# A change to a kernel

A Trainium2 kernel in raw Bass. Each change is traced through the code before it is run; then its result is given, and at the end why.

## The inputs

From the reference program:

~~~python
kernel_name = 'mk_xattn_seq_d2_seqx_r4_08a0d3'
~~~

The reference program's inputs, by name, type and shape:

~~~text
x: float32 [16, 512, 256]
ctx_768: float32 [16, 64, 192]
L0_xattn_Wqkv: float32 [256, 768]
L0_xattn_Wproj_sa: float32 [256, 256]
L0_xattn_bproj_sa: float32 [256]
L0_xattn_g1: float32 [256]
L0_xattn_b1: float32 [256]
L0_xattn_Wq_ca: float32 [256, 256]
L0_xattn_Wkv_ca: float32 [192, 512]
L0_xattn_Wproj_ca: float32 [256, 256]
L0_xattn_bproj_ca: float32 [256]
L0_xattn_g2: float32 [256]
L0_xattn_b2: float32 [256]
L0_xattn_Wff1: float32 [256, 1024]
L0_xattn_bff1: float32 [1024]
L0_xattn_Wff2: float32 [1024, 256]
L0_xattn_bff2: float32 [256]
L0_xattn_g3: float32 [256]
L0_xattn_b3: float32 [256]
L1_xattn_W_proj: float32 [192, 256]
L1_xattn_b_proj: float32 [256]
L1_xattn_g_state: float32 [256]
L1_xattn_beta_state: float32 [256]
L1_xattn_g_input: float32 [256]
L1_xattn_beta_input: float32 [256]
L1_xattn_g_out: float32 [256]
L1_xattn_beta_out: float32 [256]
L1_xattn_W_u: float32 [512, 256]
L1_xattn_b_u: float32 [256]
L1_xattn_W_r: float32 [512, 256]
L1_xattn_b_r: float32 [256]
L1_xattn_W_n: float32 [512, 256]
L1_xattn_b_n: float32 [256]
~~~

## The kernel

This version passes the check below. Parts that the changes do not touch are left out, as marked.

~~~python
import concourse.bass as bass
from concourse import mybir
from contextlib import ExitStack
def build(nc, x, ctx_768, l0_wqkv, l0_wproj_sa, l0_bproj_sa, l0_g1, l0_b1, l0_wq_ca, l0_wkv_ca, l0_wproj_ca,
          l0_bproj_ca, l0_g2, l0_b2, l0_wff1, l0_bff1, l0_wff2, l0_bff2, l0_g3, l0_b3, l1_w_proj, l1_b_proj,
          l1_g_state, l1_beta_state, l1_g_input, l1_beta_input, l1_g_out, l1_beta_out, l1_w_u, l1_b_u, l1_w_r,
          l1_b_r, l1_w_n, l1_b_n, out):
    f32 = mybir.dt.float32
    f32r = mybir.dt.float32r
    bf16 = mybir.dt.bfloat16
    ALU = mybir.AluOpType
    ACT = mybir.ActivationFunctionType
    AX = mybir.AxisListType
    B, T, D = x.shape
    C, DC = ctx_768.shape[1:]
    DFF = l0_wff1.shape[1]
    P = 128
    H = 16
    DH = D // H
    NT = T // P
    NF = D // P
    NFF = DFF // P
    NC = 2
    CK = [P, DC - P]
    HG = 4
    NG = H // HG
    NP = H // 2
    QW = 32
    EPS = 1e-5
    ATT_SCALE = float(DH) ** -0.5
    ROUTE_SCALE = float(D) ** -0.5
    MASKED = -1e30
    SA_K = 3 * DH
    SA_KM = SA_K + 2
    CA_K = 6 * DH
    CA_KM = CA_K + 4
    es = ExitStack()
    with es:
        def sb(name, shape, dt=f32):
            return es.enter_context(nc.sbuf_tensor(name, shape, dt))
        def sb_over(name, shape, dt, name2, shape2, dt2):
            with nc.sbuf_tensor(name, shape, dt) as first:
# ... lines 43 to 45 left out
        wproj_sa = sb("wproj_sa", [P, NG // 2, D])
        wproj_ca = sb("wproj_ca", [P, NG // 2, D])
# ... lines 48 to 51 left out
        wff2_hi = sb("wff2_hi", [P, NFF, D], f32r)
        wff2_lo = sb("wff2_lo", [P, NFF, D], f32r)
        wtok = sb("wtok", [P, NC, D])
        w_u = sb("w_u", [P, 2 * NF, D])
        w_r = sb("w_r", [P, 2 * NF, D])
        w_n = sb("w_n", [P, 2 * NF, D])
        COLS = ["g1", "b1", "g2", "b2", "g3", "b3", "g_state", "beta_state", "g_input", "beta_input",
                "btok", "b_u", "b_r", "b_n"]
        cols_dram = [l0_g1, l0_b1, l0_g2, l0_b2, l0_g3, l0_b3, l1_g_state, l1_beta_state, l1_g_input,
                     l1_beta_input, l1_b_proj, l1_b_u, l1_b_r, l1_b_n]
        cols = sb("cols", [P, len(COLS), NF])
        bff1 = sb("bff1", [P, NFF])
        half_bias = sb("half_bias", [P, 2, NF])
        bproj_sa_row = sb("bproj_sa_row", [P, D])
        bproj_ca_row = sb("bproj_ca_row", [P, D])
        bff2_row = sb("bff2_row", [P, D])
        btok_row = sb("btok_row", [P, D])
        gout_row = sb("gout_row", [P, D])
        bout_row = sb("bout_row", [P, D])
# ... lines 71 to 79 stand in the diff
        NORMS = ("ln1", "ln2", "ln3", "psn", "inn", "fin")
        stats_of = sb("stats", [P, len(NORMS), NT, 6])
        mv_of = sb("mv", [P, len(NORMS), NT, 2])
        ve_of = sb("ve", [P, len(NORMS), NT])
        rstd_of = sb("rstd", [P, len(NORMS), NT])
        xh = sb("xh", [P, NT, D])
        x_ln = xh
        hT_a = sb("hT_a", [P, NF, T])
        hidden_sb = hT_a
        psnT = hT_a
        hT = sb("hT", [P, NF, T])
        h3_parts, weighed_sb = sb_over("h3_parts", [P, 2, NF, T], f32r, "weighed_sb", [P, 2, 2, T], f32)
        h3_hi, h3_lo = h3_parts[:, 0], h3_parts[:, 1]
        parts = sb("parts", [P, 2, NF, T], f32r)
        part_hi, part_lo = parts[:, 0, :, :], parts[:, 1, :, :]
        att2T = part_hi.bitcast(f32)
        q_st = sb("q_st", [P, NP, T], f32r)
# ... lines 97 to 103 stand in the diff
        nmT = sb("nmT", [2 * H, T], f32r)
        gT_hi, probs = sb_over("gT_hi", [P, NFF, T], f32r, "probs", [P, 2, HG, T], f32)
        ff_f32 = probs[:, :, :, :].rearrange("p w f t -> p w (f t)")
        turned, packed = weighed_sb[:, 0], weighed_sb[:, 1]
        inv = sb("inv", [P, T // QW])
        attT = sb("attT", [P, NG // 2, T])
        ctx_sb = sb("ctx_sb", [P, DC])
        ctxT = sb("ctxT", [P, NC, P])
        k2_hi = sb("k2_hi", [P, NF, C], f32r)
        k2_lo = sb("k2_lo", [P, NF, C], f32r)
        k2_st = sb("k2_st", [P, NP, 2 * C], f32r)
        v_ca = sb("v_ca", [P, NP, 2 * QW])
        tokT = sb("tokT", [P, NF, C])
        tok = sb("tok", [P, D])
        rmax = sb("rmax", [P, 2 * NT])
        rden = sb("rden", [P, 2 * NT])
        route = turned[:, 0, 0:NT * C].rearrange("p (t c) -> p t c", c=C)
        routeT = turned[:, 0, NT * C:NT * C + 2 * P].rearrange("p (i c) -> p i c", c=P)
        gates = sb("gates", [P, 4, NF, T])
# ... lines 123 to 126 left out
        d_q = nc.dram_tensor("d_q", [2, D, T], f32, kind="Internal").ap()
        d_k = nc.dram_tensor("d_k", [2, D, T], f32, kind="Internal").ap()
        d_q2 = nc.dram_tensor("d_q2", [2, D, T], f32, kind="Internal").ap()
        d_k2 = nc.dram_tensor("d_k2", [2, D, C], f32, kind="Internal").ap()
        bank = [es.enter_context(nc.psum_tensor(f"bank{k}", [P, 512], f32)) for k in range(3)]
        acc = [es.enter_context(nc.psum_tensor("acc0", [P, 512], f32))]
        wide = [es.enter_context(nc.psum_tensor(f"wide{k}", [P, 2, 512], f32)) for k in range(2)]
        MAX_UNITS = []
        for qb in range(NT):
            per = T // ((qb + 1) * P)
            MAX_UNITS += [(qb, h, per) for h in range(0, H, 2 * per)]
        ST_UNITS = [(g, kb, pr) for g in range(NG) for kb in range(NT) for pr in range(2)]
# ... lines 139 to 141 left out
        NS = NG * NT
        NMAX = len(MAX_UNITS)
        def attend(lo, hi):
            steps = []
            for st in range(lo, hi):
                steps += [("A", "st", st)] if st < NS else []
                steps += [("A", "pv", st - 1)] if st else []
                if st and st % NT == 0:
                    steps += [("A", "norm", st // NT - 1)]
# ... lines 151 to 164 left out
        at = 0
# ... lines 166 to 172 left out
        for text, more in (("Bpsn_stat BxT", 2), ("Broute", 2), ("Bpsn_norm", 1), ("BpsnT", 1), ("BrouteT", 1),
                           ("Brouted Bra.0 Binn_stat", 1), ("Bra.1 Binn_norm", 1), ("BinnT Aload_x", 1), ("Brb.0", 1),
                           ("Brb.1", 1), ("Bu.0", 1), ("Bu.1", 1)):
# ... lines 176 to 185 left out
        PER, S = {}, {}
        def sem(name, per):
            PER[name] = per
            S[name] = es.enter_context(nc.semaphore(name))
        def n(name, b, c):
            j, off = b
            assert off * PER[name] + c > 0, "a wait for nothing"
            return j * PER[name] + (off * PER[name] + c)
        for ln in NORMS:
            sem(f"{ln}_var", NT + 1)
            sem(f"{ln}_rstd", 1)
            sem(f"{ln}_norm", NT)
        for name, per in [
            ("x_in", 16), ("x_res_in", 16), ("ctx_in", 32),
            ("h1", NF), ("h2", NF), ("h3", NF), ("psn_done", NF), ("inn_done", NF), ("xT_done", NF),
            ("q_hi_done", NF), ("k_hi_done", NF), ("q_lo_done", NF), ("k_lo_done", NF),
            ("q_hi_out", 16 * NF), ("q_lo_out", 16 * NF), ("k_hi_out", 16 * NF), ("k_lo_out", 16 * NF),
            ("q2_hi_out", 16 * NF), ("q2_lo_out", 16 * NF), ("k2_hi_out", 16), ("k2_lo_out", 16),
            ("q_stacked", 16 * 6), ("k_stacked", 16 * 6), ("q2_stacked", 16 * 6), ("k2_stacked", 16 * 12),
            ("v_done", 2), ("ctxT_done", 1), ("k2_hi_done", 1), ("k2_lo_done", 1), ("v2_done", 2),
# ... lines 206 to 212 stand in the diff
            ("exp2_done", NP // 2), ("pv2_turned", NG), ("sum2_inv", NG), ("pv2_divided", NG),
            ("att2_done", NG // 2), ("x2_done", 2),
            ("x_biased", 1), ("x1b_done", 1), ("x2b_done", 1), ("h3_hi_done", NF), ("h3_lo_done", NF),
            ("gelu_done", NFF), ("gelu_hi", NFF), ("gelu_lo", NFF), ("x3_done", NT),
            ("rmax_done", 1), ("rbias_done", 1), ("rexp_done", NT), ("rtotal_done", 1), ("rden_done", 1),
            ("routeT_done", 1), ("routed_done", NT), ("tr_done", NF), ("tu_done", NF), ("rp_done", NF),
            ("cand_done", NF), ("diff_done", NF), ("step_done", NF), ("new_done", NF), ("gained", 1),
            ("y_done", 1),
        ]:
            sem(name, per)
        sem("y_stored", 16)
        sem("y_left", 1)
        BANK_OF = {
            "ln1T": [(("ln1T", f), ("h1", f + 1)) for f in range(NF)],
            "q": [(("q", f), ("q_lo_done", f + 1)) for f in range(NF)],
            "k": [(("k", f), ("k_lo_done", f + 1)) for f in range(NF)],
            "negm": [(("negmT", 0), ("nmT_done", 1))],
            "ctxT": [(("ctxT", 0), ("ctxT_done", 1))],
# ... lines 231 to 244 left out
            "new": [(("new", i), ("fin_norm", 2 * i + 2)) for i in range(2)],
        }
        for g in range(NG):
# ... lines 248 to 259 left out
        ACC_OF = {("pv", NT * g): [(("pv", g), ("pv_turned", g + 1))] for g in range(NG)}
        ACC_OF["ra", 0] = [(("r", 0), ("tr_done", 1))]
        WIDE_OF = {("max", u): [(("max", u), ("max_done", u + 1))] for u in range(len(MAX_UNITS))}
        WIDE_OF.update({("st", st): [(("st", u), ("exp_done", u + 1)) for u in (2 * st, 2 * st + 1)]
                        for st in range(NS)})
        WIDE_OF.update({("max2", t): [(("max2", t), ("max2_done", t + 1))] for t in range(NT)})
        WIDE_OF.update({("st2", u): [(("st2", u), ("exp2_done", u + 1))] for u in range(NP // 2)})
        BY_STEPS = {("pv", g): ("pv_used", NT * (g + 1)) for g in range(NG)}
# ... lines 268 to 270 left out
        for ring, tiles, of in (("bank", bank, BANK_OF), ("acc", acc, ACC_OF), ("wide", wide, WIDE_OF)):
# ... lines 272 to 321 left out
        def outs_batch(now, b, use):
            if use == "q2":
                return now.batch("P"), 0
            if use == "q":
                return (now.batch("B"), 1) if now.phase not in ("fill0", "fill1") else (None, 0)
            return b, 1
        def run(eng, now, steps):
            for phase, (_, order) in PHASES.items():
                now.phase = phase
                if phase == "loop":
                    for now.j in range(B - 3):
                        for stage, name, i in order:
                            if name in steps:
                                steps[name](now.batch(stage), i)
                    now.j = 0
                else:
                    for stage, name, i in order:
                        if name in steps:
                            steps[name](now.batch(stage), i)
# ... lines 341 to 350 stand in the diff
        x_v = x.rearrange("b (t p) d -> b p t d", p=P)
        out_v = out.rearrange("b (t p) d -> b p t d", p=P)
        @block.sync
        def _(sp):
            loads = {first_in: 0, w_in: 0}
            def load(dst, src, arrived=w_in):
                loads[arrived] += 16
                sp.dma_start(dst, src).then_inc(arrived, 16)
            load(wqkv[:, :, :], l0_wqkv.rearrange("(f p) n -> p f n", p=P), first_in)
            sp.dma_start(x_ln[:, :, :], x_v[0]).then_inc(S["x_in"], 16)
            with nc.allow_non_contiguous_dma(reason="vectors over features, once"):
                for i, v in enumerate(cols_dram):
                    load(cols[:, i, :], v.rearrange("(f p) -> p f", p=P), first_in)
                load(bff1[:, :], l0_bff1.rearrange("(f p) -> p f", p=P), first_in)
            assert loads[first_in] == N_FIRST
            def load_rest(b, _):
                if now.phase != "fill0":
                    return
                for row, v in ((bproj_sa_row, l0_bproj_sa), (bproj_ca_row, l0_bproj_ca), (bff2_row, l0_bff2),
# ... lines 370 to 379 left out
                for dst, w in ((wproj_sa, l0_wproj_sa), (wproj_ca, l0_wproj_ca)):
                    wv = w.rearrange("(q e j d) n -> e j d q n", e=2, j=HG, d=DH)
                    for j in range(HG):
                        for e in range(2):
                            row = j * QW + e * DH
                            load(dst[row:row + DH, :, :], wv[e, j])
# ... lines 386 to 400 left out
            def load_x(b, _):
# ... lines 402 to 404 left out
                sp.dma_start(xs[:, :, :], x_v[b[0] + b[1]]).then_inc(S["x_res_in"], 16)
# ... lines 406 to 412 left out
            def stack(b, name, dram, slots, dst, base_odd):
                for p in range(2):
# ... lines 415 to 417 left out
                    src = dram[p].rearrange("(m e d) t -> e d m t", e=2, d=DH)
                    for slot in range(3):
                        if slots[slot] == p:
                            for e in range(2):
                                row = e * base_odd + slot
                                sp.dma_start(dst[row:row + 3 * DH - slot:3, :, :].bitcast(f32), src[e])\
# ... lines 424 to 426 left out
            def stack_a(b, _):
                if now.phase != "fill0":
                    sp.wait_ge(S["exp_done"], n("exp_done", b, 0))
                stack(b, "q", d_q, Q_SLOTS, q_st, P // 2)
                stack(b, "k", d_k, K_SLOTS, k_st, P // 2)
# ... lines 432 to 436 left out
            def stack_k2(b, _):
                for p, part in enumerate(("hi", "lo")):
                    out_sem = f"k2_{part}_out"
                    sp.wait_ge(S[out_sem], n(out_sem, b, 16))
                    src = d_k2[p].rearrange("(m e d) c -> e d m c", e=2, d=DH)
                    for slot, of in enumerate((1, 0, 0)):
                        if of == p:
                            for e in range(2):
                                row = e * 3 * DH + slot
                                for half in range(2):
                                    heads = slice(4 * half, 4 * half + 4)
                                    sp.dma_start(k2_st[row:row + 3 * DH - slot:3, heads, e * C:e * C + C].bitcast(f32),
                                                 src[e][:, heads, :]).then_inc(S["k2_stacked"], 16)
            def maxima(b, ready, done, dst, row_of):
                sp.wait_ge(S[ready], n(ready, b, 1))
                for part in range(4):
                    row = row_of(part)
                    sp.dma_start(dst[row:row + 1, :, :].bitcast(f32), nmT[part * NP:part * NP + NP, :].bitcast(f32))\
                      .then_inc(S[done], 16)
            run(sp, now, {
                "load_p": load_p, "load_ctx": load_ctx, "load_x": load_x, "load_rest": load_rest,
                "q": lambda b, _: parts_out(b, "q", d_q),
                "k": lambda b, _: parts_out(b, "k", d_k),
                "q2": lambda b, _: parts_out(b, "q2", d_q2),
                "stack": stack_a, "k2": k2_out, "k2_stack": stack_k2,
                "stack2": lambda b, _: stack(b, "q2", d_q2, Q_SLOTS, q2_st, 3 * DH),
                "negm": lambda b, _: maxima(b, "nmT_done", "max_stacked", q_st, lambda p: p // 2 * 64 + SA_K + p % 2),
                "negm2": lambda b, _: maxima(b, "nmT2_done", "max2_stacked", q2_st, lambda p: CA_K + p),
# ... lines 465 to 482 stand in the diff
                k = NORMS.index(ln)
                def step(b, _):
                    pool.wait_ge(S[f"{ln}_var"], n(f"{ln}_var", b, NT + 1))
                    pool.tensor_tensor(rstd_of[:, k, :], ve_of[:, k, :], neg_half[:, :], ALU.pow)\
                        .then_inc(S[f"{ln}_rstd"], 1)
                return step
            def bias(tile, row, ready, count, done):
                def step(b, _):
                    pool.wait_ge(S[ready], n(ready, b, count))
                    for t in range(NT):
                        last = pool.tensor_tensor(tile[:, t, :], tile[:, t, :], row[:, :], ALU.add)
                    last.then_inc(S[done], 1)
                return step
            def finish(b, _):
                pool.wait_ge(S["fin_norm"], n("fin_norm", b, NT))
                for t in range(NT):
                    last = pool.tensor_tensor(y_sb[:, t, :], y_sb[:, t, :], gout_row[:, :], ALU.mult)
                last.then_inc(S["gained"], 1)
                pool.wait_ge(S["gained"], n("gained", b, 1))
                for t in range(NT):
                    last = pool.tensor_tensor(y_sb[:, t, :], y_sb[:, t, :], bout_row[:, :], ALU.add)
                last.then_inc(S["y_done"], 1)
                pool.wait_ge(S["y_done"], n("y_done", b, 1))
# ... lines 506 to 515 stand in the diff
            act.wait_ge(first_in, N_FIRST)
            act.wait_ge(consts_dve, N_CONST_DVE)
            act.wait_ge(consts, N_CONST)
            now = Now()
            def turned(use, dst, done, gain, bias):
                def step(b, _):
                    for f in range(NF):
                        ps = full(act, now, (use, f))
                        act.activation(dst[:, f, :], ps[:, :], ACT.Identity, scale=col(gain, f), bias=col(bias, f))\
                           .then_inc(S[done], 1)
                return step
            def turned_high(b, _):
                for f in range(NF):
                    ps = full(act, now, ("ln3T", f))
                    for dst, done in ((hT, "h3"), (h3_hi, "h3_hi_done")):
                        act.activation(dst[:, f, :], ps[:, :], ACT.Identity, scale=col("g3", f), bias=col("b3", f))\
                           .then_inc(S[done], 1)
            def high(use, before):
                def step(b, _):
                    for f in range(NF):
                        ps = full(act, now, (use, f))
                        ob, own = outs_batch(now, b, use)
                        if ob is not None and f == 0:
                            act.wait_ge(S[f"{before}_lo_done"], n(f"{before}_lo_done", ob, own * NF))
                            act.wait_ge(S[f"{before}_hi_out"], n(f"{before}_hi_out", ob, own * 16 * NF))
                        act.activation(part_hi[:, f, :], ps[:, :], ACT.Copy).then_inc(S[f"{use}_hi_done"], 1)
                return step
# ... lines 543 to 549 stand in the diff
                ps = full(act, now, ("ctxT", 0))
                act.activation(ctxT[:, 0, :], ps[:, 0:P], ACT.Copy)
                act.activation(ctxT[0:CK[1], 1, :], ps[0:CK[1], P:2 * P], ACT.Copy).then_inc(S["ctxT_done"], 1)
            def keys2_high(b, _):
                ps = full(act, now, ("k2", 0))
                act.activation(k2_hi[:, :, :], ps[:, 0:NF * C].rearrange("p (f c) -> p f c", f=NF), ACT.Copy)\
                   .then_inc(S["k2_hi_done"], 1)
            def values2(b, _):
                ps = full(act, now, ("v2", 0))
                for e in range(2):
                    rows = slice(e * C, e * C + C)
                    act.activation(v_ca[rows, :, e * QW:e * QW + DH],
                                   ps[rows, 0:D].rearrange("p (t e d) -> p e t d", e=2, d=DH)[:, e], ACT.Copy)\
                       .then_inc(S["v2_done"], 1)
            def tokens_turned(b, _):
                ps = full(act, now, ("tokT", 0))
                for f in range(NF):
                    act.activation(tokT[:, f, :], ps[:, f * C:f * C + C], ACT.Identity, bias=col("btok", f))\
                       .then_inc(S["tokT_done"], 1)
            def maxima(use, done):
                def step(b, _):
                    ps = full(act, now, (use, 0))
                    act.activation(nmT[:, :], ps[0:2 * H, :], ACT.Copy).then_inc(S[done], 1)
                return step
            def exps(b, st):
                kb = st % NT
                if st == 0 and now.phase == "fill1":
                    act.wait_ge(prepared, N_PREPARED)
                for pr in range(2):
                    ps = full(act, now, ("st", 2 * st + pr))
                    if st >= 2:
                        act.wait_ge(S["pv_used"], n("pv_used", b, st - 1))
                    act.activation(probs[:, st % 2, 2 * pr:2 * pr + 2, kb * P:T], ps[:, :, 0:T - kb * P], ACT.Exp,
                                   scale=ATT_SCALE).then_inc(S["exp_done"], 1)
# ... lines 584 to 589 left out
            def gelu(b, f):
# ... lines 591 to 593 left out
                act.activation(hidden_sb[:, f % 2, :], ps[:, :], ACT.Gelu, bias=bff1[:, f:f + 1])\
                   .then_inc(S["gelu_done"], 1)
                act.activation(gT_hi[:, f, :], ps[:, :], ACT.Gelu, bias=bff1[:, f:f + 1]).then_inc(S["gelu_hi"], 1)
# ... lines 597 to 600 left out
            def route_exps(b, _):
                ps = full(act, now, ("route", 0))
                act.wait_ge(S["rbias_done"], n("rbias_done", b, 1))
                for t in range(NT):
                    act.activation(route[:, t, :], ps[:, t * C:t * C + C], ACT.Exp, bias=rmax[:, NT + t:NT + t + 1],
# ... lines 606 to 610 left out
            def gate(i, use, dst, done):
                def step(b, f):
                    ps = full(act, now, (use, f))
                    act.activation(dst[:, f, :], ps[:, :], ACT.Tanh, scale=0.5, bias=half_bias[:, i, f:f + 1])\
                       .then_inc(S[done], 1)
                return step
            def candidate(b, f):
                ps = full(act, now, ("n", f))
                act.activation(cand[:, f, :], ps[:, :], ACT.Tanh, bias=col("b_n", f)).then_inc(S["cand_done"], 1)
            run(act, now, {
                "ln1T": turned("ln1T", hT_a, "h1", "g1", "b1"),
                "q": high("q", "q2"), "k": high("k", "q"), "q2": high("q2", "k"),
                "v": values, "ctxT": ctx_turned, "k2": keys2_high, "v2": values2, "tokT": tokens_turned,
                "ln2T": turned("ln2T", hT, "h2", "g2", "b2"),
                "ln3T": turned_high,
                "psnT": turned("psnT", psnT, "psn_done", "g_state", "beta_state"),
                "innT": turned("innT", hT, "inn_done", "g_input", "beta_input"),
                "negm": maxima("negmT", "nmT_done"), "negm2": maxima("negm2T", "nmT2_done"),
                "st": exps, "st2": exps2,
                "ff1": gelu, "xT": state_turned, "route": route_exps, "routeT": route_turned,
                "rb": gate(0, "r", t_r, "tr_done"), "u": gate(1, "u", t_u, "tu_done"), "n": candidate,
            })
        @block.vector
        def _(dve):
            dve.memset(k_st[:, :, :].bitcast(f32), 1.0).then_inc(consts_dve, 1)
            dve.memset(k2_st[:, :, :].bitcast(f32), 0.0).then_inc(consts_dve, 1)
            dve.wait_ge(consts_dve, 2)
            dve.memset(k2_st[CA_K:CA_K + 2, :, 0:C].bitcast(f32), 1.0).then_inc(consts_dve, 1)
            dve.memset(k2_st[CA_K:CA_KM, :, C:2 * C].bitcast(f32), 1.0).then_inc(consts_dve, 1)
# ... lines 640 to 646 stand in the diff
            dve.tensor_scalar(half_bias[:, 0, :], cols[:, COLS.index("b_r"), :], 0.5, None, ALU.mult)\
               .then_inc(consts_dve, 1)
            dve.tensor_scalar(half_bias[:, 1, :], cols[:, COLS.index("b_u"), :], 0.5, None, ALU.mult)\
               .then_inc(consts_dve, 1)
            now = Now()
            def new_state(t):
                _, k, _, _ = PLACE[now.phase, ("new", t // 2)]
                return bank[k][:, (t % 2) * D:(t % 2) * D + D]
            def stat(ln, src, ready=None):
                k = NORMS.index(ln)
                stats, mv, ve = stats_of[:, k], mv_of[:, k], ve_of[:, k]
                def step(b, _):
                    if ready is not None:
                        dve.wait_ge(S[ready[0]], n(ready[0], b, ready[1]))
                    for t in range(NT):
                        if ln == "fin" and t % 2 == 0:
                            full(dve, now, ("new", t // 2))
                        dve.bn_stats(stats[:, t, :], src(t))
# ... lines 665 to 699 left out
            def maximum(b, u):
                qb, h, per = MAX_UNITS[u]
                w = (qb + 1) * P
                ps = full(dve, now, ("max", u))
                dve.tensor_reduce(negm[:, qb, h:h + 2 * per].rearrange("p (m e) -> p e m", e=2),
                                  ps[:, :, 0:per * w].rearrange("p a (h w) -> p a h w", w=w), AX.X, ALU.max,
# ... lines 706 to 721 left out
            def normalise(use, turned, packed, att, names):
                blocked, inverted, divided, done = names
                blocks = turned.rearrange("p (t r) -> p t r", r=QW)
                pairs = packed.rearrange("p (t e r) -> p e t r", e=2, r=DH)
                def step(b, g):
# ... lines 727 to 731 left out
                    dve.reciprocal(inv[:, :], blocks[:, :, DH]).then_inc(S[inverted], 1)
# ... lines 733 to 735 left out
                    dve.tensor_tensor(pairs[:, g % 2], blocks[:, :, 0:DH],
                                      inv[:, :].unsqueeze(2).to_broadcast([P, T // QW, DH]), ALU.mult)\
# ... lines 738 to 744 left out
            def residual(use, src, biased, done):
                def step(b, i):
# ... lines 747 to 749 left out
                    dve.tensor_tensor(xs[:, 2 * i:2 * i + 2, :], ps[:, :].rearrange("p (t d) -> p t d", t=2),
                                      src[:, 2 * i:2 * i + 2, :], ALU.add).then_inc(S[done], 1)
                return step
            def hidden_residual(b, t):
                if t == 0:
                    dve.wait_ge(S["x2b_done"], n("x2b_done", b, 1))
                ps = full(dve, now, ("ff2", t))
                dve.tensor_tensor(xs[:, t, :], ps[:, 0:D], xs[:, t, :], ALU.add).then_inc(S["x3_done"], 1)
# ... lines 758 to 811 left out
            run(dve, now, {
                "ln1_stat": stat("ln1", of(x_ln), ("x_in", 16)), "ln1_norm": norm("ln1", of(x_ln), x_ln),
                "ln2_stat": stat("ln2", of(xs), ("x1_done", 2)), "ln2_norm": norm("ln2", of(xs), xh),
                "ln3_stat": stat("ln3", of(xs), ("x2_done", 2)), "ln3_norm": norm("ln3", of(xs), xh),
                "psn_stat": stat("psn", of(xs), ("x3_done", NT)), "psn_norm": norm("psn", of(xs), xh),
                "inn_stat": stat("inn", of(routed), ("routed_done", NT)), "inn_norm": norm("inn", of(routed), xh),
                "fin_stat": stat("fin", new_state), "fin_norm": norm("fin", new_state, y_sb),
                "q": low("q", "q2_lo_out"), "k": low("k", "q_lo_out"), "q2": low("q2", "k_lo_out"),
                "k2": keys2_low, "tok": tokens, "max": maximum, "max2": maximum2,
                "split_max": split_max(negm, "max_done", len(MAX_UNITS), "nm_hi_done", "nm_lo_done"),
                "negm2": split_max(negm2, "max2_done", NT, "nm2_hi_done", "nm2_lo_done"),
                "norm": normalise("pv", turned[:, 0, :], packed[:, 0, :], attT,
                                  ("pv_turned", "sum_inv", "pv_divided", "att_done")),
                "norm2": normalise("pv2", turned[:, 1, :], packed[:, 1, :], att2T,
                                   ("pv2_turned", "sum2_inv", "pv2_divided", "att2_done")),
                "proj": residual("proj", xs, "x_biased", "x1_done"),
                "prepare": prepare, "ln3T": h3_low, "ff1": hidden_low,
                "proj2": residual("proj2", xs, "x1b_done", "x2_done"), "ff2": hidden_residual,
                "route": route_max, "routeT": route_sum, "routed": routed_norm, "rb": reset, "n": update,
            })
        @block.tensor
# ... lines 833 to 838 stand in the diff
                def step(b, _):
                    for f in range(NF):
                        ps = free(pe, now, b, (use, f))
                        for t in range(NT):
                            if f == 0:
                                pe.wait_ge(S[ready], n(ready, b, t + 1))
                            last = pe.transpose(ps[:, t * P:t * P + P], src[:, t, f * P:f * P + P], ident[:, :])
                        last.then_inc(filled(now, (use, f)), 1)
                return step
            def project_T(use, w, at, rhs, ready):
                def step(b, _):
                    for f in range(NF):
                        ps = free(pe, now, b, (use, f))
                        for kt in range(NF):
                            pe.wait_ge(S[ready], n(ready, b, kt + 1))
                            last = pe.matmul(ps[:, :], w[:, kt, at + f * P:at + f * P + P], rhs[:, kt, :],
                                             start=(kt == 0), stop=(kt == NF - 1))
                        last.then_inc(filled(now, (use, f)), 1)
                return step
# ... lines 858 to 864 left out
            def ctx_turn(b, _):
                ps = free(pe, now, b, ("ctxT", 0))
                pe.wait_ge(S["ctx_in"], n("ctx_in", b, 32))
                for c in range(NC):
                    last = pe.transpose(ps[0:CK[c], c * P:c * P + P], ctx_sb[:, c * P:c * P + CK[c]], ident[:, :])
# ... lines 870 to 878 left out
                    last.then_inc(filled(now, (use, 0)), 1)
                return step
            def ctx_rows(use, w, at):
                def step(b, _):
                    ps = free(pe, now, b, (use, 0))
                    for c in range(NC):
                        last = pe.matmul(ps[:, 0:D], ctxT[0:CK[c], c, :], w[0:CK[c], c, at:at + D],
                                         start=(c == 0), stop=(c == NC - 1))
                    last.then_inc(filled(now, (use, 0)), 1)
                return step
            def scores(b, u):
                if u == 0:
                    pe.wait_ge(S["q_stacked"], n("q_stacked", b, PER["q_stacked"]))
                    pe.wait_ge(S["k_stacked"], n("k_stacked", b, PER["k_stacked"]))
                qb, h0, per = MAX_UNITS[u]
                w = (qb + 1) * P
                ps = free(pe, now, b, ("max", u))
                for i in range(2 * per):
# ... lines 897 to 906 stand in the diff
                    pe.wait_ge(S["q2_stacked"], n("q2_stacked", b, PER["q2_stacked"]))
                    pe.wait_ge(S["k2_stacked"], n("k2_stacked", b, PER["k2_stacked"]))
                ps = free(pe, now, b, ("max2", t))
                for m in range(NP):
                    at = (m % 4) * 2 * C
                    last = pe.matmul(ps[:, m // 4, at:at + 2 * C], q2_st[0:CA_K, m, t * P:t * P + P],
                                     k2_st[0:CA_K, m, :], start=True, stop=True)
                last.then_inc(filled(now, ("max2", t)), 1)
            def turn_max(use, ready):
                def step(b, _):
                    ps = free(pe, now, b, (use, 0))
                    pe.wait_ge(S[ready], n(ready, b, 1))
                    for t in range(NT):
                        last = pe.transpose(ps[0:2 * H, t * P:t * P + P],
                                            nm2[:, t, :, :].bitcast(f32).rearrange("p a h -> p (a h)"), ident[:, :])
                    last.then_inc(filled(now, (use, 0)), 1)
                return step
            def scores_T(b, st):
                g, kb = st // NT, st % NT
                if st == 0:
                    pe.wait_ge(S["max_stacked"], n("max_stacked", b, 64))
                for pr in range(2):
                    u = 2 * st + pr
# ... lines 930 to 948 stand in the diff
                if u == 0:
                    pe.wait_ge(S["max2_stacked"], n("max2_stacked", b, 64))
                ps = free(pe, now, b, ("st2", u))
                for i in range(2):
                    last = pe.matmul(ps[:, i, :], k2_st[0:CA_KM, 2 * u + i, :], q2_st[0:CA_KM, 2 * u + i, :],
                                     start=True, stop=True)
                last.then_inc(filled(now, ("st2", u)), 1)
            def weigh2(b, g):
                if g == 0:
                    pe.wait_ge(S["v2_done"], n("v2_done", b, 2))
                ps = free(pe, now, b, ("pv2", g))
                pe.wait_ge(S["exp2_done"], n("exp2_done", b, g + 1))
                for i in range(2):
                    last = pe.matmul(ps[i * 2 * QW:i * 2 * QW + 2 * QW, :], v_ca[:, 2 * g + i, :],
                                     probs2[:, 2 * g + i, :], start=True, stop=True)
                last.then_inc(filled(now, ("pv2", g)), 1)
            def project_out(use, w, src, done):
                def step(b, i):
                    ps = free(pe, now, b, (use, i))
                    for t in (2 * i, 2 * i + 1):
                        for q in range(NG // 2):
                            if t == 0:
                                pe.wait_ge(S[done], n(done, b, q + 1))
                            last = pe.matmul(ps[:, (t % 2) * D:(t % 2) * D + D], src[:, q, t * P:t * P + P],
                                             w[:, q, :], start=(q == 0), stop=(q == NG // 2 - 1))
                    last.then_inc(filled(now, (use, i)), 1)
                return step
            def hidden(b, f):
                ps = free(pe, now, b, ("ff1", f))
                first = True
                for kt in range(NF):
                    cols_f = slice(f * P, f * P + P)
# ... lines 981 to 991 left out
            def hidden_out(b, t):
                ps = free(pe, now, b, ("ff2", t))
                tokens = slice(t * P, t * P + P)
# ... lines 995 to 1004 left out
            def prepare(b, _):
                if now.phase == "fill0":
                    pe.wait_ge(w_in, N_LOAD)
                    pe.wait_ge(prepared, N_PREPARED)
# ... lines 1009 to 1017 left out
            def route_turn(b, _):
                ps = free(pe, now, b, ("routeT", 0))
                pe.wait_ge(S["rexp_done"], n("rexp_done", b, NT))
                for i in range(2):
                    last = pe.transpose(ps[:, i * P:i * P + P],
                                        turned[:, 0, 2 * i * C:2 * i * C + 2 * C], ident[:, :])
                last.then_inc(filled(now, ("routeT", 0)), 1)
            def route_tokens(b, _):
                pe.wait_ge(S["routeT_done"], n("routeT_done", b, 1))
                pe.wait_ge(S["tok_done"], n("tok_done", b, 1))
                for i in range(2):
                    ps = free(pe, now, b, ("routed", i))
                    rows = slice(i * C, i * C + C)
                    for t in (i, i + 2):
                        last = pe.matmul(ps[:, (t // 2) * D:(t // 2) * D + D], routeT[rows, t // 2, :], tok[rows, :],
# ... lines 1033 to 1047 left out
            def new_turn(b, _):
                for i in range(2):
# ... lines 1050 to 1052 left out
                    for t in (2 * i, 2 * i + 1):
                        for f in range(NF):
                            at = (t % 2) * D + f * P
                            last = pe.transpose(ps[:, at:at + P], cand[:, f, t * P:t * P + P], ident[:, :])
                    last.then_inc(filled(now, ("new", i)), 1)
            run(pe, now, {
                "ln1T": turn("ln1T", x_ln, "ln1_norm"), "ln2T": turn("ln2T", xh, "ln2_norm"),
                "ln3T": turn("ln3T", xh, "ln3_norm"), "psnT": turn("psnT", xh, "psn_norm"),
                "innT": turn("innT", xh, "inn_norm"), "xT": turn("xT", xs, "x3_done"),
# ... lines 1062 to 1066 left out
                "negm2": turn_max("negm2T", "nm2_lo_done"), "st": scores_T, "pv": weigh, "st2": scores2_T,
# ... lines 1068 to 1070 left out
                "prepare": prepare, "ff1": hidden, "ff2": hidden_out, "route": route_scores, "routeT": route_turn,
# ... lines 1072 to 1099 left out
~~~

## The check

Each version is built for the chip and then run in the instruction-level simulator with its race detector on. The run must end, and the outputs must be finite and agree with the reference within bounds. A version can fail by a data race, a semaphore race, a deadlock, NaN or inf, wrong values, a read of memory that it has not written, or a refusal by the build. The simulator fills memory that was never written with NaN and refuses most reads of bytes that still belong to an earlier tile.

## Change 1, to the kernel above

~~~diff
--- before.py
+++ after.py
@@ -71,9 +71,8 @@
         def col(name, f):
             return cols[:, COLS.index(name), f:f + 1]
         ident = sb("ident", [P, P])
-        ident_bf = sb("ident_bf", [P, P], bf16)
-        mask_bf = sb("mask_bf", [P, P], bf16)
-        maskT_bf = sb("maskT_bf", [P, P], bf16)
+        halves_bf = sb("halves_bf", [P, 2, P], bf16)
+        mask_bf = sb("mask_bf", [P, 2, P], bf16)
         neg_half = sb("neg_half", [P, NT])
         mark = sb("mark", [P, 1])
         xs = sb("xs", [P, NT, D])
@@ -97,7 +96,8 @@
         k_st = sb("k_st", [P, NP, T], f32r)
         q2_st = sb("q2_st", [P, NP, T], f32r)
         gT_lo = q2_st
-        v_sa = sb("v_sa", [P, NT, H, QW])
+        v_sa = sb("v_sa", [P, NT, (H - 1) * (DH + 1) + QW])
+        v_heads = v_sa[:, :, 0:H * (DH + 1)].rearrange("p t (h d) -> p t h d", h=H)
         negm = sb("negm", [P, NT, H])
         negm2 = sb("negm2", [P, NT, H])
         nm2 = sb("nm2", [P, NT, 2, H], f32r)
@@ -206,7 +206,7 @@
             ("tokT_done", NF), ("tok_done", 1),
             ("max_done", len(MAX_UNITS)), ("nm_hi_done", 1), ("nm_lo_done", 1), ("nmT_done", 1),
             ("max_stacked", 64),
-            ("exp_done", len(ST_UNITS)), ("pv_used", NG * NT),
+            ("exp_done", len(ST_UNITS)), ("hidden", len(ST_UNITS)), ("pv_used", NG * NT),
             ("pv_turned", NG), ("sum_inv", NG), ("pv_divided", NG), ("att_done", NG // 2), ("x1_done", 2),
             ("q2_hi_done", NF), ("q2_lo_done", NF),
             ("max2_done", NT), ("nm2_hi_done", 1), ("nm2_lo_done", 1), ("nmT2_done", 1), ("max2_stacked", 64),
@@ -341,10 +341,11 @@
         first_in = es.enter_context(nc.semaphore("first_in"))
         w_in = es.enter_context(nc.semaphore("w_in"))
         prepared = es.enter_context(nc.semaphore("prepared"))
+        halved = es.enter_context(nc.semaphore("halved"))
         zeroed = es.enter_context(nc.semaphore("zeroed"))
         consts = es.enter_context(nc.semaphore("consts"))
         consts_dve = es.enter_context(nc.semaphore("consts_dve"))
-        N_ZERO, N_CONST, N_CONST_DVE, N_PREPARED = 6, 5, 10, 5
+        N_ZERO, N_CONST, N_CONST_DVE, N_PREPARED = 5, 3, 10, 5
         N_FIRST = 16 * (len(COLS) + 2)
         N_LOAD = 16 * (6 + 6 + 2 * NC + 2 * 2 * HG)
         block = es.enter_context(nc.Block())
@@ -465,18 +466,29 @@
             })
         @block.gpsimd
         def _(pool):
-            for tile in (v_sa, ident, ident_bf, mask_bf, maskT_bf, v_ca):
+            for tile in (v_sa, ident, halves_bf, mask_bf, v_ca):
                 pool.memset(tile[:], 0.0).then_inc(zeroed, 1)
             pool.memset(neg_half[:, :], -0.5).then_inc(consts, 1)
             pool.wait_ge(zeroed, N_ZERO)
             pool.affine_select(out=ident[:, :], in_=ident[:, :], compare_op=ALU.not_equal, fill=1.0, base=0,
                                pattern=[[-1, P]], channel_multiplier=1).then_inc(consts, 1)
-            pool.affine_select(out=ident_bf[:, :], in_=ident_bf[:, :], compare_op=ALU.not_equal, fill=1.0, base=0,
-                               pattern=[[-1, P]], channel_multiplier=1).then_inc(consts, 1)
-            pool.affine_select(out=mask_bf[:, :], in_=mask_bf[:, :], compare_op=ALU.is_ge, fill=MASKED, base=0,
-                               pattern=[[-1, P]], channel_multiplier=1).then_inc(consts, 1)
-            pool.affine_select(out=maskT_bf[:, :], in_=maskT_bf[:, :], compare_op=ALU.is_ge, fill=MASKED, base=0,
-                               pattern=[[1, P]], channel_multiplier=-1).then_inc(consts, 1)
+            for r in range(2):
+                for h in range(2):
+                    block = halves_bf[:, h, 64 * h:64 * h + 64]
+                    pool.affine_select(out=block, in_=block, compare_op=ALU.not_equal, fill=1.0, base=-64 * r,
+                                       pattern=[[-1, 64]], channel_multiplier=1).then_inc(halved, 1)
+                    pool.wait_ge(halved, 2 * r + h + 1)
+            pool.memset(mask_bf[:, 0, 64:P], MASKED).then_inc(consts, 1)
+            for h in range(2):
+                block = mask_bf[:, h, 64 * h:64 * h + 64]
+                pool.affine_select(out=block, in_=block, compare_op=ALU.is_ge, fill=MASKED, base=-64,
+                                   pattern=[[-1, 64]], channel_multiplier=1).then_inc(halved, 1)
+                pool.wait_ge(halved, 5 + 3 * h)
+                pool.memset(mask_bf[0:64, h, 64 * h:64 * h + 64], 0.0).then_inc(halved, 1)
+                pool.wait_ge(halved, 6 + 3 * h)
+                pool.affine_select(out=block, in_=block, compare_op=ALU.is_ge, fill=MASKED, base=0,
+                                   pattern=[[-1, 64]], channel_multiplier=1).then_inc(halved, 1)
+            pool.wait_ge(halved, 10)
             pool.wait_ge(consts, N_CONST)
             now = Now()
             def root(ln):
@@ -506,10 +518,17 @@
                 pool.dma_start(out_v[b[0] + b[1]], y_sb[:, :, :]).then_inc(S["y_stored"], 16)
                 pool.wait_ge(S["y_stored"], n("y_stored", b, 16))
                 pool.tensor_tensor(mark[:, :], neg_half[:, 0:1], neg_half[:, 0:1], ALU.mult).then_inc(S["y_left"], 1)
+            def hide(b, st):
+                kb = st % NT
+                for pr in range(2):
+                    pool.wait_ge(S["exp_done"], n("exp_done", b, 2 * st + pr + 1))
+                    block = probs[:, st % 2, 2 * pr:2 * pr + 2, kb * P:kb * P + P]
+                    pool.affine_select(out=block, in_=block, compare_op=ALU.is_ge, fill=0.0, base=0,
+                                       pattern=[[0, 2], [1, P]], channel_multiplier=-1).then_inc(S["hidden"], 1)
             run(pool, now, {**{f"{ln}_stat": root(ln) for ln in NORMS},
                             "bias_a": bias(xs, bproj_sa_row, "x_res_in", 16, "x_biased"),
                             "ln2_norm": bias(xs, bproj_ca_row, "ln2_norm", NT, "x1b_done"),
-                            "ln3_norm": bias(xs, bff2_row, "ln3_norm", NT, "x2b_done"), "fin_norm": finish})
+                            "ln3_norm": bias(xs, bff2_row, "ln3_norm", NT, "x2b_done"), "fin_norm": finish, "st": hide})
             pool.wait_ge(S["y_stored"], n("y_stored", (0, B), 0))
         @block.scalar
         def _(act):
@@ -543,7 +562,7 @@
             def values(b, i):
                 ps = full(act, now, ("v", i))
                 for t in range(2):
-                    last = act.activation(v_sa[:, 2 * i + t, :, 0:DH],
+                    last = act.activation(v_heads[:, 2 * i + t, :, 0:DH],
                                           ps[:, t * D:t * D + D].rearrange("p (h d) -> p h d", h=H), ACT.Copy)
                 last.then_inc(S["v_done"], 1)
             def ctx_turned(b, _):
@@ -640,7 +659,7 @@
             dve.wait_ge(consts_dve, 4)
             dve.memset(k2_st[CA_K:CA_K + 2, :, C:2 * C].bitcast(f32), 0.0).then_inc(consts_dve, 1)
             dve.wait_ge(zeroed, N_ZERO)
-            dve.memset(v_sa[:, :, :, DH:DH + 1], 1.0).then_inc(consts_dve, 1)
+            dve.memset(v_heads[:, :, :, DH:DH + 1], 1.0).then_inc(consts_dve, 1)
             dve.memset(v_ca[0:C, :, DH:DH + 1], 1.0).then_inc(consts_dve, 1)
             dve.memset(v_ca[C:2 * C, :, QW + DH:QW + DH + 1], 1.0).then_inc(consts_dve, 1)
             dve.wait_ge(first_in, N_FIRST)
@@ -833,6 +852,7 @@
         def _(pe):
             pe.wait_ge(first_in, N_FIRST)
             pe.wait_ge(consts, N_CONST)
+            pe.wait_ge(halved, 10)
             pe.wait_ge(consts_dve, N_CONST_DVE)
             now = Now()
             def turn(use, src, ready):
@@ -897,10 +917,13 @@
                     e, m, at = i % 2, (h0 + i) // 2, (i // 2) * w
                     pe.matmul(ps[:, e, at:at + w], q_st[64 * e:64 * e + SA_K, m, qb * P:qb * P + P],
                               k_st[64 * e:64 * e + SA_K, m, 0:w], start=(i < 2), stop=False)
-                for e in range(2):
-                    diagonal = ps[:, e, 0:per * w].rearrange("p (h w) -> p h w", w=w)[:, :, qb * P:w]
-                    last = pe.matmul(diagonal, ident_bf[:, :], mask_bf[:, :].unsqueeze(1).to_broadcast([P, per, P]),
-                                     start=False, stop=True)
+                for s in range(2):
+                    for e in range(2):
+                        rows = slice(64 * e, 64 * e + 64)
+                        diagonal = ps[:, e, 0:per * w].rearrange("p (h w) -> p h w", w=w)[:, :, qb * P + 64 * s:w]
+                        last = pe.matmul(diagonal, halves_bf[rows, s, :],
+                                         mask_bf[rows, s, 64 * s:P].unsqueeze(1).to_broadcast([64, per, P - 64 * s]),
+                                         start=False, stop=(s == 1))
                 last.then_inc(filled(now, ("max", u)), 1)
             def scores2(b, t):
                 if t == 0:
@@ -930,19 +953,17 @@
                     ps = free(pe, now, b, ("st", u))
                     m = (HG * g + 2 * pr) // 2
                     for i in range(2):
-                        pe.matmul(ps[:, i, 0:T - kb * P], k_st[64 * i:64 * i + SA_KM, m, kb * P:kb * P + P],
-                                  q_st[64 * i:64 * i + SA_KM, m, kb * P:T], start=True, stop=False)
-                    for i in range(2):
-                        last = pe.matmul(ps[:, i, 0:P], ident_bf[:, :], maskT_bf[:, :], start=False, stop=True)
+                        last = pe.matmul(ps[:, i, 0:T - kb * P], k_st[64 * i:64 * i + SA_KM, m, kb * P:kb * P + P],
+                                         q_st[64 * i:64 * i + SA_KM, m, kb * P:T], start=True, stop=True)
                     last.then_inc(filled(now, ("st", u)), 1)
             def weigh(b, st):
                 g, kb = st // NT, st % NT
                 if st == 0:
                     pe.wait_ge(S["v_done"], n("v_done", b, 2))
                 ps = free(pe, now, b, ("pv", g)) if kb == 0 else acc[0]
-                pe.wait_ge(S["exp_done"], n("exp_done", b, 2 * st + 2))
+                pe.wait_ge(S["hidden"], n("hidden", b, 2 * st + 2))
                 for j in range(HG):
-                    last = pe.matmul(ps[j * QW:j * QW + QW, kb * P:T], v_sa[:, kb, HG * g + j, :],
+                    last = pe.matmul(ps[j * QW:j * QW + QW, kb * P:T], v_sa[:, kb, (HG * g + j) * (DH + 1):(HG * g + j) * (DH + 1) + QW],
                                      probs[:, st % 2, j, kb * P:T], start=(kb == 0), stop=(kb == NT - 1))
                 last.then_inc(S["pv_used"], 1)
             def scores2_T(b, u):
~~~

### Trace

1. Hunks in order.
- Tiles: `ident_bf`, `mask_bf` [P,P] and `maskT_bf` become `halves_bf` and `mask_bf`, both [P,2,P] bf16.
- `v_sa` becomes [P,NT,(H-1)*(DH+1)+QW], with the view `v_heads`.
- Semaphores: `hidden` with per = len(ST_UNITS), and `halved`; N_ZERO 6→5, N_CONST 5→3.
- Pool setup: new fills of `halves_bf` and `mask_bf`.
- Pool: step `hide` on "st", in place on `probs`.
- ACT `values` and the DVE ones memset go through `v_heads`.
- PE: start-up wait on `halved`; `scores` adds four 64-row mask matmuls; `scores_T` drops its mask matmuls; `weigh` waits on `hidden` and slices `v_sa` at stride 17.

2. Space. The bf16 tiles go from 768 to 1024 bytes per partition. `v_sa` goes from 4·16·32·4 = 8192 to 4·287·4 = 4592 bytes (H=16, QW=32; DH=16 with D=256, which fits `ps[:, t*D:t*D+D]` for two t in 512 columns). The sum shrinks.

3. Setup counts. The zero loop has five tiles, so `zeroed` reaches 5 = N_ZERO. `consts` gets neg_half, ident and the memset of `mask_bf[:, 0, 64:P]`: 3 = N_CONST. `halved` gets 4 from the halves loop and 3 for each of two h: 10, the value that both PE and Pool await.

4. Can a Pool op in the chain see unfinished bytes? The Trainium skill's GPSIMD engine page says that consecutive Pool instructions are no barrier between cores; here every operand starts at partition 0, so each core revisits only its own partitions, and the waits order the chain in any case.
- Halves: (r,h) = (0,0),(0,1),(1,0),(1,1) wait for 1,2,3,4, so the second visit to each block is ordered.
- Mask h=0: the select makes 5, wait 5; the memset makes 6, wait 6; the select makes 7.
- Mask h=1: its select is on other columns and makes 8. `wait_ge(halved, 8)` needs all eight increments, hence number 7 too. Then 9, wait 9, 10.
- The memset of `mask_bf[:, 0, 64:P]` touches no block: h=0 is columns 0..63 of plane 0, h=1 is plane 1. It follows the wait on `zeroed`, and PE sees it through `consts`.

5. Contents. In `halves_bf[:, h, 64h:64h+64]`, the condition p - j - 64r != 0 keeps, so ones land at p=j and p=64+j. Each 64-row half holds an identity that feeds output rows 64h...
For mask block h, base -64 keeps where p-64 >= j; rows 0..63 all become MASKED, then 0 by the memset, then MASKED where j>p. Rows 64.. have p>=j always in the last select and stay as built. Both halves hold the strict upper triangle. Plane 0 also has MASKED in columns 64..127, right for queries 0..63. Plane 1 columns 0..63 are never used, since the slice starts at 64·s.

6. `scores`, first unit: qb=0, per=4, w=128. Eight products go by e to bank e of `ps`, started by i=0 and i=1. For s=0 the diagonal is [128,4,128] against rhs [64,4,128]; for s=1 it is [128,4,64] against [64,4,64]. Output row q<64 gets mask[q,0,k] from s=0 and 0 from s=1; q>=64 gets 0·MASKED = 0 from s=0 and the triangle from s=1. Middle unit, qb=2: per=1, w=384, columns 256.. and 320..383. Last, qb=3: w=512, columns 384.. and 448..511. All stay in one bank.

7. Does start=False accumulate? All diagonal columns were written by the products after the bank's first start cleared its bits, so the bits are set and both s add. The stop flag leaves 64 columns of each head's diagonal block with no stopping matmul; the PSUM page states that the last flag has no effect on hardware, and columns below qb*P had no stop in the old form either.

8. Could two row tiles write one bank at once? That page warns that this collides. Products for e use rows 64e..64e+47, and mask matmuls for e use 64e..64e+63: the same row half, always into `ps[:, e]`. Neighbours with different e differ in bank. No collision arises here.

9. `v_sa` bytes. Head h occupies 17h..17h+15 with a one at 17h+16. `weigh` for head 15 reads 255..286; the tile has 287 columns. Columns 272..286 are zero from the Pool memset. ACT writes [P,16,16] through `v_heads`, and `v_done` of 2 is awaited before the first weigh, so the neighbour head's values exist. The output rows j*32+17.. now hold the next head's sums instead of zeros; are they consumed? `blocks[:, :, DH]` and `blocks[:, :, 0:DH]` take only 0..16 of each 32, so the spill is dropped. `DH:DH+1` of `v_heads` is the ones column, never overwritten by ACT.

10. `scores_T`. i=0 and i=1 write separate banks with start and stop both true; columns 0:T-kb*P are exactly what Exp reads. The exponent now sees future keys, less a maximum over the causal keys only. Can it overflow? Scaled by 1/4, after layer norm, it would take about 88 above the row's maximum for inf. The drawn weights are not printed; ordinary scales stay far below.

11. `hide` geometry. Partition = key, column = query. Value j - p >= 0 keeps query>=key, else 0. Block [128,2,128], pattern [[0,2],[1,128]]: counts match. Columns kb*P..kb*P+127 were written by Exp, whose slice begins at kb*P (kb=3: 384..511). All SBUF f32, so Pool may touch it.

12. Order around `probs`. st=0: Pool waits exp_done 1, 2 and makes hidden 1, 2; PE waits `hidden` 2. st=5: exp_done 11, 12; PE waits 12. st=15: 32 = per. The off-diagonal columns reach PE through ACT→Pool→PE, transitively. Reuse: Exp of st waits pv_used st-1, which is weigh st-2 complete, itself after hide st-2. Exp of st=0,1 and the writers of `gT_hi` share these bytes; their guards stand partly in omitted lines, but they had to follow PE's weigh reads, and every hide now precedes those.

13. Can Pool stall the ring? `attend` lists st(st), then pv(st-1), so hide(st-1) is listed before pv(st-1), and all engines run PHASES in one order. Pool's other steps (root, bias, `finish` with its `y_stored` wait) depend on earlier-listed steps, on DVE's part of the same step or on Pool's own operations. Exp(st) needs weigh(st-2), which is listed before it. No cycle appears. WIDE release stays on `exp_done`, which reads PSUM only by ACT; Pool never touches PSUM.

14. Names. `block` is assigned locally inside the Pool function, while `@block.scalar` is evaluated in `build`; no clash. Whether `ident_bf` or `maskT_bf` occurs in omitted lines cannot be seen; printed uses are all replaced.

15. Weighing: no fault was found. The riskiest new access is Pool's in-place rewrite of `probs`, closed by `pe.wait_ge(S["hidden"], n("hidden", b, 2 * st + 2))` with the `pv_used` wait in `exps`. What remains is overflow in the unmasked Exp and the omitted lines. The forecast is a pass.

Verdict before the run: it passes the check (chance of passing: 86 in 100).

### Result

The version passed the check.

## Why change 1 passed

A near version failed with a data race:

~~~text
PsumBankConflict: PSUM bank conflict (core 0): PE WRITE(wide0) and the earlier PE WRITE(wide0) both use PSUM bank 4, partitions 0-31, and nothing orders them: the earlier instruction is PE instruction #33 and engine PE is only synchronized with PE instructions through #16. PSUM collision: two Tensor Engine matmuls from different row tiles (stationary operands at SBUF partitions 0 and 64, tiling mode 64x128) write the same PSUM bank quadrant (partitions 0-127 and 0-127) without ordering. The PE array runs different row tiles of one tiling mode concurrently; on trn2 this is NRT error 1004 (PSUM_COLLISION) at 4 or more fp32 columns per matmul and silently wrong sums at 1-2 columns.
[cut]
~~~

From that version to this one (the hunks that bear on the fault; 7 others are left out):

~~~diff
--- before.py
+++ after.py
@@ -72,6 +72,6 @@
             return cols[:, COLS.index(name), f:f + 1]
         ident = sb("ident", [P, P])
-        ident_bf = sb("ident_bf", [P, P], bf16)
-        mask_bf = sb("mask_bf", [P, P], bf16)
+        halves_bf = sb("halves_bf", [P, 2, P], bf16)
+        mask_bf = sb("mask_bf", [P, 2, P], bf16)
         neg_half = sb("neg_half", [P, NT])
         mark = sb("mark", [P, 1])
@@ -471,8 +473,21 @@
             pool.affine_select(out=ident[:, :], in_=ident[:, :], compare_op=ALU.not_equal, fill=1.0, base=0,
                                pattern=[[-1, P]], channel_multiplier=1).then_inc(consts, 1)
-            pool.affine_select(out=ident_bf[:, :], in_=ident_bf[:, :], compare_op=ALU.not_equal, fill=1.0, base=0,
-                               pattern=[[-1, P]], channel_multiplier=1).then_inc(consts, 1)
-            pool.affine_select(out=mask_bf[:, :], in_=mask_bf[:, :], compare_op=ALU.is_ge, fill=MASKED, base=0,
-                               pattern=[[-1, P]], channel_multiplier=1).then_inc(consts, 1)
+            for r in range(2):
+                for h in range(2):
+                    block = halves_bf[:, h, 64 * h:64 * h + 64]
+                    pool.affine_select(out=block, in_=block, compare_op=ALU.not_equal, fill=1.0, base=-64 * r,
+                                       pattern=[[-1, 64]], channel_multiplier=1).then_inc(halved, 1)
+                    pool.wait_ge(halved, 2 * r + h + 1)
+            pool.memset(mask_bf[:, 0, 64:P], MASKED).then_inc(consts, 1)
+            for h in range(2):
+                block = mask_bf[:, h, 64 * h:64 * h + 64]
+                pool.affine_select(out=block, in_=block, compare_op=ALU.is_ge, fill=MASKED, base=-64,
+                                   pattern=[[-1, 64]], channel_multiplier=1).then_inc(halved, 1)
+                pool.wait_ge(halved, 5 + 3 * h)
+                pool.memset(mask_bf[0:64, h, 64 * h:64 * h + 64], 0.0).then_inc(halved, 1)
+                pool.wait_ge(halved, 6 + 3 * h)
+                pool.affine_select(out=block, in_=block, compare_op=ALU.is_ge, fill=MASKED, base=0,
+                                   pattern=[[-1, 64]], channel_multiplier=1).then_inc(halved, 1)
+            pool.wait_ge(halved, 10)
             pool.wait_ge(consts, N_CONST)
             now = Now()
@@ -902,10 +918,11 @@
                     pe.matmul(ps[:, e, at:at + w], q_st[64 * e:64 * e + SA_K, m, qb * P:qb * P + P],
                               k_st[64 * e:64 * e + SA_K, m, 0:w], start=(i < 2), stop=False)
-                for e, r in ((0, 0), (1, 1), (0, 1), (1, 0)):
-                    rows = slice(64 * r, 64 * r + 64)
-                    diagonal = ps[:, e, 0:per * w].rearrange("p (h w) -> p h w", w=w)[:, :, qb * P + 64 * r:w]
-                    last = pe.matmul(diagonal, ident_bf[rows, :],
-                                     mask_bf[rows, 64 * r:P].unsqueeze(1).to_broadcast([64, per, P - 64 * r]),
-                                     start=False, stop=(e != r))
+                for s in range(2):
+                    for e in range(2):
+                        rows = slice(64 * e, 64 * e + 64)
+                        diagonal = ps[:, e, 0:per * w].rearrange("p (h w) -> p h w", w=w)[:, :, qb * P + 64 * s:w]
+                        last = pe.matmul(diagonal, halves_bf[rows, s, :],
+                                         mask_bf[rows, s, 64 * s:P].unsqueeze(1).to_broadcast([64, per, P - 64 * s]),
+                                         start=False, stop=(s == 1))
                 last.then_inc(filled(now, ("max", u)), 1)
             def scores2(b, t):
~~~

The fragile place is the mask matmuls in `scores`, which add to banks that 64-row products have just written. `rows = slice(64 * e, 64 * e + 64)` with `diagonal = ps[:, e, ...]` keeps every write of bank e on the row tile of its products, `q_st[64 * e:64 * e + SA_K, ...]`.

The near version looped `for e, r in ((0, 0), (1, 1), (0, 1), (1, 0))` and took rows from r, so the last two pairs wrote bank e from the other row tile. The message names PE against PE on `wide0`, bank 4, stationary operands at partitions 0 and 64. Three `bank` tensors and `acc0` precede `wide0`, so bank 4 is likely its e=0 half, and the later write likely the (0, 1) matmul. The message does not say what #33 is.

The rule is in the message and in the skill's PSUM page: different row tiles of one tiling mode may not write one bank quadrant together, and PE queue order does not prevent it.

Keeping one row tile per bank requires each 64-row half to serve both query halves. Hence `halves_bf` repeats an identity in both halves for each s, and `mask_bf` repeats the triangle. The old kernel's mask matmul used all 128 rows of `ident_bf`, so it was not confined to one 64-row tile.

On a chip. No chip run of this version is shown, and a pass in the simulator leaves that open.

The trace in hindsight. The forecast was right. Step 8 decided it: products and masks for e share rows 64e onward and write only `ps[:, e]`. Steps 5 and 6 carry the values; recounted, the triangle stands in both row halves, and each s feeds only its own 64 output rows. Recounts agree: `halved` 4+3+3 = 10, `v_sa` width 15·17+32 = 287, `hidden` 4·4·2 = 32. Step 10's "ordinary scales stay far below" was a guess about weights; the pass settles it for the test inputs. Steps 12, 13 and 14 lean on left-out lines for the guards of `gT_hi`, for the remaining phase order and for leftover uses of `ident_bf`; the pass settles the first two in the simulator only, and the last at the build.

To carry over. When a full-height matmul that accumulates into a PSUM bank is split into 64-row matmuls, list for each bank the start partition of every stationary operand that writes it, and check that unordered writers of one bank quadrant in one tiling mode share a row tile.
